# A change to a kernel

A Trainium2 kernel in raw Bass. Each change is traced through the code before it is run; then its result is given, and at the end why.

## The inputs

The reference program's inputs, by name, type and shape:

~~~text
L0_attn_x: float32 [4, 1024, 512]
L0_attn_Wq: float32 [512, 512]
L0_attn_Wk: float32 [512, 512]
L0_attn_Wv: float32 [512, 512]
L0_attn_Wo: float32 [512, 512]
L0_attn_rms_w: float32 [512]
L0_ffn_W_syn: float32 [2048, 512]
L0_ffn_b_syn: float32 [2048]
L0_ffn_W_out: float32 [512, 2048]
L0_ffn_b_out: float32 [512]
L0_ffn_gamma: float32 [512]
L0_ffn_beta: float32 [512]
~~~

## The kernel

This version passes the check below. Parts that the changes do not touch are left out, as marked.

~~~python
from contextlib import ExitStack
import concourse.bass as bass
from concourse import mybir
F32 = mybir.dt.float32
F16 = mybir.dt.float16
BF16 = mybir.dt.bfloat16
I32 = mybir.dt.int32
ALU = mybir.AluOpType
ACT = mybir.ActivationFunctionType
AX = mybir.AxisListType
PMAX = bass.bass_isa.ReduceOp.max
PADD = bass.bass_isa.ReduceOp.add
P = 128
E = 512
H, DH = 16, 32
HG = H // 4
N = 2048
KB = E // P
NB = N // P
TOPK = max(1, int(N * (1.0 - 0.9)))
# ... lines 21 to 26 stand in the diff
LN_EPS = 1e-5
RANKS = 32
AIM = 19.5
SEGS = 16
SEG = N // SEGS
# ... lines 32 to 35 left out
def build(nc, x, Wq, Wk, Wv, Wo, rms_w, W_syn, b_syn, W_out, b_out, gamma, beta,
          t_rot, t_dmask, t_qdec, t_kdec, t_rc, t_keep, t_ident, t_iota, out):
    ctx = ExitStack()
    with ctx:
        def sb(name, shape, dt):
            return ctx.enter_context(nc.sbuf_tensor(name, shape, dt))[:]
        def pb(name):
            return ctx.enter_context(nc.psum_tensor(name, [P, 512], F32))[:]
        def sem(name):
            return ctx.enter_context(nc.semaphore(name))
# ... lines 46 to 52 stand in the diff
        kdec = sb("kdec", [P, H], F32)
        rc = sb("rc", [P, CHUNKS, HG], F32)
# ... lines 55 to 61 stand in the diff
        bet = sb("bet", [P, E], F32)
        area1 = sb("area1", [P, 4 * N], F32)
        z = area1[:, 0:2 * N].rearrange("p (r n) -> p r n", r=2)
        masked = area1[:, 2 * N:3 * N]
# ... lines 66 to 71 stand in the diff
        Pr = sb("Pr", [P, 2, 4, P], F32)
        unused = Pr.rearrange("p r j c -> p (r j c)").bitcast(F16)
# ... lines 74 to 80 stand in the diff
        xhl = sb("xhl", [P, 2, E], F16)
        xT = sb("xT", [P, 2, 2 * KB, P], F16)
# ... lines 83 to 88 stand in the diff
        pair_b = sb("pair_b", [P, 2 * E], F32)
        y, o = pair_b[:, 0:E], pair_b[:, E:2 * E]
# ... lines 91 to 97 left out
        def col(name, n=1):
            k = names.setdefault(name, sum(m for m in widths.values()))
            widths.setdefault(name, n)
            return c[:, k:k + n]
# ... lines 102 to 108 stand in the diff
        ndh, off, vq = col("ndh"), col("off"), col("vq")
        gs, so, ppp = col("gs"), col("so"), col("ppp")
        scale_syn, scale_out = col("scale_syn"), col("scale_out")
        fb8 = col("fb8", 8)
        failint = sb("failint", [P, 1], I32)
        pc = sb("pc", [P, 64], F32)
# ... lines 115 to 120 stand in the diff
        syn_in = [woutT32[:, 0:N], woutT32[:, N:2 * N], area1[:, 0:N], area1[:, N:2 * N]]
        out_in = [area1[:, 3 * N:4 * N], area1[:, 3 * N:4 * N], syn_in[0], syn_in[1]]
        qkv_in = area2.rearrange("p (m b d) -> p m b d", m=3, b=KB)
        free_x, free_xn = (r[:, 3:5, :].rearrange("p a n -> p (a n)").bitcast(F16) for r in (xr, xn))
# ... lines 125 to 127 left out
        sbank = [pb("sbank0"), pb("sbank1"), pb("sbank2")]
        p_av, p_ffn, p_wo = pb("p_av"), pb("p_ffn"), pb("p_wo")
        SCORES = [1, 2, 0, 1]
# ... lines 131 to 144 stand in the diff
            "ffn_done", "y_ready", "yst", "rstdD_ready", "yg_ready", "out_ready", "out_stored", "seed", "passed")}
        block = ctx.enter_context(nc.Block())
# ... lines 147 to 152 left out
        def wait(eng, name, tile, per, n):
            value = tile.n * per + n
            if tile.known and value <= 0:
                return
            eng.wait_ge(S[name], value)
        def apart(eng):
            eng.sem_inc(S["passed"], 1)
        def slot(ring, t):
            return ring[:, bass.ds(t.n % RING, 1), :].rearrange("p a n -> p (a n)") if not t.known else ring[:, t.n % RING, :]
# ... lines 162 to 173 left out
        def _(sp):
            ws = W_syn.rearrange("(b p) d -> p b d", p=P)
            wt = W_out.rearrange("(b p) n -> p b n", p=P)
            def rows(vector, n):
                return vector.rearrange("(a n) -> a n", a=1).broadcast_to([P, n])
            def load(dst, src, name):
                sp.dma_start(dst, src).then_inc(S[name], 16)
            def load_x(n):
                load(xr[:, n, :], x[n * P:(n + 1) * P, :], f"x_loaded{n % 2}")
            def first_loads():
# ... lines 184 to 188 left out
                load(bs16, b_syn.rearrange("(p a) -> p a", p=P), "b_loaded")
            def second_loads():
                for q in range(4):
                    load(syn_in[q].rearrange("p (b d) -> p b d", d=E), ws[:, 4 * q:4 * q + 4, :], f"syn_loaded{q}")
                load(gb, rows(b_syn, N), "rows_loaded")
                load(gam, rows(gamma, E), "rows_loaded")
            def third_loads():
# ... lines 196 to 215 stand in the diff
            def step(sp, i, p):
                a, b, u, d = stage(i, p, 2), stage(i, p, 1), stage(i, p, -1), stage(i, p, -2)
# ... lines 218 to 263 left out
                if b:
                    if b.known and b.n == 0:
                        syn_transposes()
                    for m, name in enumerate(("qST", "kST")):
# ... lines 268 to 271 left out
                        sp.dma_start_transpose(qkst[:, m], qks[:, m].rearrange("p h a d -> p (h a d)")).then_inc(S[name], 16)
                    if b.known and b.n == 0:
                        fourth_loads()
                    if b.known and b.n == 1:
                        out_transpose(2, 2)
                        out_transpose(3, 2)
                        sp.wait_ge(S["out_sign"], 6)
# ... lines 279 to 283 left out
        def _(act):
            def sums(w, parts):
                for q in parts:
# ... lines 287 to 293 stand in the diff
                                         accum_out=pc[:, n:n + 1]).then_inc(S[f"{w}_abs"], 1)
            def sign(w, src, dst, thr):
                act.wait_ge(S[f"{w}_thr"], 1)
                nc.scalar.activation(dst, src, ACT.Sign, bias=thr, scale=BELOW).then_inc(S[f"{w}_sign"], 1)
            def qkv_sums(m):
# ... lines 299 to 301 left out
                nc.scalar.activation(signs_b, qkv_in[:, m].rearrange("p b d -> p (b d)"), ACT.Abs,
                                     accum_out=pc[:, 24 + m:25 + m]).then_inc(S["qkv_abs"], 1)
            def qkv_high(m):
                act.wait_ge(S["qkv_scale"], m + 1)
                nc.scalar.activation(wqkv[:, 0, :, m * E:(m + 1) * E], qkv_in[:, m], ACT.Copy,
                                     scale=pc[:, 36 + m:37 + m]).then_inc(S["qkv_whi"], 1)
            def step(act, i, p):
                a, b, t, u = stage(i, p, 2), stage(i, p, 1), stage(i, p, 0), stage(i, p, -1)
                tile0 = t and t.known and t.n == 0
                def qkv_out(b, m):
                    wait(act, "qkv_done", b, 3, m + 1)
                    if m == 0:
                        wait(act, "kv_done", b, 1, -1)
                        wait(act, "vd_ready", b, 1, -1)
                    dst = qk[:, b.par, m * E:(m + 1) * E] if m < 2 else v[:, b.par, :]
                    nc.scalar.activation(dst, proj[(b.par + m) % 2], ACT.Copy,
                                         scale=QS / (WS * XS)).then_inc(S["qkv_out"], 1)
# ... lines 319 to 321 left out
                if t:
# ... lines 323 to 325 left out
                    if tile0:
                        act.wait_ge(S["synT3"], 16)
                    nc.scalar.activation(unused, z[:, t.par, :], ACT.Sign, bias=nt0, accum_out=s1).then_inc(S["sum1"], 1)
                if u:
                    wait(act, "h_ready", u, 1, 1)
                    wait(act, "hiT", u, 16, 0)
# ... lines 332 to 337 stand in the diff
                        act.wait_ge(S["constants"], 5)
                    for j in range(4):
                        head = slice(DH * j, DH * j + DH)
                        nc.scalar.activation(stateD[head, :, head], state[head, :].rearrange("p (g e) -> p g e", g=HG),
                                             ACT.Copy).then_inc(S["stateD_ready"], 1)
                    wait(act, "nt_step", t, 5, 2)
                    nc.scalar.activation(unused, z[:, t.par, :], ACT.Sign, bias=nt1, accum_out=s2).then_inc(S["sum2"], 1)
                def high_x():
                    wait(act, "xn_ready", a, 1, 1)
                    wait(act, "xT_ready", a, 16, 0)
                    nc.scalar.activation(xhl[:, 0, :], slot(xn, a), ACT.Copy).then_inc(S["xh_ready"], 1)
# ... lines 349 to 362 left out
                if t:
                    wait(act, "nt_step", t, 5, 5)
                    nc.scalar.activation(unused, z[:, t.par, :], ACT.Sign, bias=nt2, scale=BELOW,
                                         accum_out=s3).then_inc(S["sum3"], 1)
                if b and b.known and b.n == 0:
                    sums("syn", (2,))
                    qkv_out(b, 1)
                    sums("syn", (3,))
                    qkv_out(b, 2)
                    sign("syn", syn_in[1], signs_b, syn_thr[1])
                    sign("syn", syn_in[1], syn_t[1], syn_thr[0])
                    qkv_out(Tile(0, 1), 0)
                    sign("syn", syn_in[3], signs_c, syn_thr[1])
                    qkv_out(Tile(0, 1), 1)
                    sign("syn", syn_in[3], syn_t[3], syn_thr[0])
                    qkv_out(Tile(0, 1), 2)
                elif tile0:
# ... lines 380 to 383 left out
                    qkv_out(b, 2)
                if t and t.known and t.n == 1:
# ... lines 386 to 392 stand in the diff
                        wait(act, "rot_step", b, 4, 4)
                        wait(act, "kST" if m else "qST", b, 16, 0)
                        src = qk[:, b.par, m * E:(m + 1) * E].rearrange("p (h d) -> p h d", h=H)
# ... lines 396 to 409 stand in the diff
                    act.wait_ge(S["synT0"], 16)
                    sign("out", out_in[2], out_t[2], out_thr[0])
                    act.wait_ge(S["synT1"], 16)
                    sign("out", out_in[3], hl[:, 1, :], out_thr[1])
                    sign("out", out_in[3], out_t[3], out_thr[0])
                    act.wait_ge(S["out_tern"], 1)
                    sign("out", out_in[1], signs_b, out_thr[1])
                    act.wait_ge(S["out_tern"], 2)
# ... lines 418 to 420 left out
        def _(pool):
            nc.gpsimd.memset(mhalf, -0.5).then_inc(S["constants"], 1)
            nc.gpsimd.memset(half, 0.5).then_inc(S["constants"], 1)
            nc.gpsimd.memset(ones, 1.0).then_inc(S["constants"], 1)
            nc.gpsimd.memset(state, 0.0).then_inc(S["constants"], 1)
            nc.gpsimd.memset(stateD.rearrange("p g c -> p (g c)"), 0.0).then_inc(S["constants"], 1)
            pool.wait_ge(S["constants"], 5)
            def across(dst, src, op, name):
                nc.gpsimd.partition_all_reduce(dst, src, P, op).then_inc(S[name], 1)
            def step(pool, i, p):
                a, b, t, u, d = (stage(i, p, k) for k in (2, 1, 0, -1, -2))
                if t:
                    wait(pool, "qkv_out", t, 3, 3)
                    wait(pool, "kv_done", t, 1, 0)
                    if t.known and t.n == 0:
                        pool.wait_ge(S["tables_loaded"], 6 * 16)
                        pool.wait_ge(S["syn_tern"], 4)
                    nc.gpsimd.tensor_tensor(vd.rearrange("p (h e) -> p h e", h=H),
                                            v[:, t.par, :].rearrange("p (h e) -> p h e", h=H),
# ... lines 440 to 446 stand in the diff
                    ch = t.n % CHUNKS
                    k = rc[:, ch, :] if t.known else rc[:, bass.ds(ch, 1), :].rearrange("p a g -> p (a g)")
                    nc.gpsimd.tensor_tensor(kvs.rearrange("p (g e) -> p g e", g=HG), state.rearrange("p (g e) -> p g e", g=HG),
                                            k.unsqueeze(2).to_broadcast([P, HG, DH]), ALU.mult).then_inc(S["kvs_ready"], 1)
                if a:
                    wait(pool, "ln_stat", a, 3, 3)
                    nc.gpsimd.tensor_tensor(rstd, ve, mhalf, ALU.pow).then_inc(S["rstd_ready"], 1)
# ... lines 454 to 459 left out
                if u and not (u.known and u.n == NT - 1):
# ... lines 461 to 464 left out
                    nc.gpsimd.tensor_tensor(hl[:, 1, :], masked, hl[:, 0, :], ALU.subtract).then_inc(S["lo_ready"], 1)
# ... lines 466 to 471 stand in the diff
                    nc.gpsimd.tensor_tensor(xhl[:, 1, :], slot(xn, a), xhl[:, 0, :], ALU.subtract).then_inc(S["xl_ready"], 1)
                    def biases(a):
                        wait(pool, "xl_ready", a, 1, 1)
                        apart(pool)
                        nc.gpsimd.tensor_tensor(slot(xn, a), slot(xn, a), boutx, ALU.add).then_inc(S["xnb_ready"], 1)
# ... lines 477 to 484 stand in the diff
                        biases(a)
                if b:
                    if b.known and b.n == 0:
# ... lines 488 to 498 stand in the diff
                        apart(pool)
                        nc.gpsimd.tensor_tensor(r4[:, :, a_], q4[:, :, 1 - a_, 0:8], sn,
                                                ALU.mult).then_inc(S["rot_step"], 1)
                    wait(pool, "rot_step", b, 4, 2)
                    apart(pool)
                    nc.gpsimd.tensor_tensor(q4[:, :, :, 0:8], q4[:, :, :, 0:8], cos, ALU.mult).then_inc(S["rot_step"], 1)
                    wait(pool, "rot_step", b, 4, 3)
                    nc.gpsimd.tensor_tensor(q4[:, :, :, 0:8], q4[:, :, :, 0:8], r4, ALU.add).then_inc(S["rot_step"], 1)
                    if b.known and b.n == 1:
                        pool.wait_ge(S["out_rows"], 1)
                        across(pc[:, 19:20], pc[:, 18:19], PADD, "out_sum")
                    for m in range(2):
                        wait(pool, "qk_hi", b, 2, m + 1)
                        nc.gpsimd.tensor_tensor(qks[:, m, :, 2 - m, :],
# ... lines 513 to 518 stand in the diff
                    wait(pool, "sq_ready", t, 1, 1)
                    nc.gpsimd.tensor_tensor(sq[:, 0:2, :], sq[:, 0:2, :], sq[:, 2:4, :], ALU.add).then_inc(S["sq_sum"], 1)
                    wait(pool, "sq_sum", t, 2, 1)
                    nc.gpsimd.tensor_tensor(sq[:, 0, :], sq[:, 0, :], sq[:, 1, :], ALU.add).then_inc(S["sq_sum"], 1)
                    wait(pool, "fail_ready", t, 1, 1)
                    apart(pool)
                    nc.gpsimd.partition_all_reduce(failint, fail, P, PMAX).then_inc(S["fail_all"], 1)
            run_steps(pool, step)
        @block.tensor
        def _(pe):
            after = {(1, 0): ("qkv_out", 2), (1, 1): ("qkv_out", 3), (0, 3): ("qkv_out", 6), (0, 4): ("qkv_out", 5),
                     (1, 3): ("z_out", 4), (1, 4): ("z_out", 3)}
            def step(pe, i, p):
                b, t, u, d = (stage(i, p, k) for k in (1, 0, -1, -2))
                def projection(b, n):
# ... lines 534 to 547 left out
                    if n < 3:
                        pairs = [(k + KB * l, wqkv[:, w, k, n * E:(n + 1) * E]) for k in range(KB)
                                 for l, w in ((0, 0), (0, 1), (1, 0))]
                    else:
                        pairs = [(k, wsynT[:, 4 * (n - 3):4 * (n - 2), k % KB, :]) for k in range(2 * KB)]
                    bank = proj[(b.par + n) % 2]
                    for m, (k, w) in enumerate(pairs):
                        last = nc.tensor.matmul(bank, xT[:, b.par, k, :], w, start=m == 0, stop=m == len(pairs) - 1)
                    last.then_inc(S["qkv_done" if n < 3 else "z_done"], 1)
                def scores(g):
# ... lines 558 to 567 left out
                    for j in range(4):
                        h = 4 * g + j
                        last = nc.tensor.matmul(sbank[SCORES[g]][:, j * P:(j + 1) * P], qkst[0:96, 1, h, :],
                                                qkst[0:96, 0, h, :], start=True, stop=True)
                    last.then_inc(S["scores_done"], 1)
                def values(g):
                    wait(pe, "P_ready", t, 4, g + 1)
                    for j in range(4):
                        h = 4 * g + j
                        last = nc.tensor.matmul(p_av[32 * j:32 * j + 32, g * P:(g + 1) * P],
# ... lines 578 to 580 left out
                def network(d):
# ... lines 582 to 586 left out
                    for k in range(2 * NB):
                        if k == NB:
                            wait(pe, "loT", d, 16, 16)
                        last = nc.tensor.matmul(p_ffn, hT[:, k, :], woutT[:, k % NB, :], start=k == 0,
# ... lines 591 to 594 left out
                def q_transposed():
                    wait(pe, "rot_step", t, 4, 4)
                    if t.known and t.n == 0:
                        pe.wait_ge(S["tables_loaded"], 6 * 16)
                        pe.wait_ge(S["constants"], 5)
                    wait(pe, "veR_ready", t, 1, 0)
                    for g in range(HG):
                        last = nc.tensor.transpose(sbank[0][:, g * P:(g + 1) * P],
                                                   qk[:, t.par, g * P:(g + 1) * P], ident)
                    last.then_inc(S["qT_done"], 1)
# ... lines 605 to 615 left out
                    for n in range(3):
                        projection(Tile(0, 1), n)
# ... lines 618 to 624 stand in the diff
                    last.then_inc(S["inter_done"], 1)
# ... lines 626 to 631 stand in the diff
                    scores(3)
                    values(0)
# ... lines 634 to 641 left out
                if t:
# ... lines 643 to 647 left out
                    for h in range(H):
                        g, j = h // 4, h % 4
                        last = nc.tensor.matmul(sbank[2][32 * j:32 * j + 32, g * DH:(g + 1) * DH],
                                                qk[:, t.par, E + h * DH:E + (h + 1) * DH],
                                                vd[:, h * DH:(h + 1) * DH], start=True, stop=True)
                    last.then_inc(S["kv_done"], 1)
                if b:
                    projection(b, 6)
# ... lines 656 to 668 stand in the diff
            done = [0]
            def then(ins):
                done[0] += 1
                ins.then_inc(S["seed"], 1)
                dve.wait_ge(S["seed"], done[0])
            def pow2(dst, src):
                then(nc.vector.tensor_scalar(dst.bitcast(I32), src.bitcast(I32), 0x7F800000, None, ALU.bitwise_and))
            def ternary(w, src, dst, scratch, thr):
                then(nc.vector.tensor_scalar(scratch, src, thr[0], 2.0, ALU.is_gt, ALU.mult))
                then(nc.vector.tensor_scalar(dst, src, thr[1], 2.0, ALU.is_lt, ALU.mult))
                nc.vector.tensor_tensor(dst, scratch, dst, ALU.subtract).then_inc(S[f"{w}_tern"], 1)
# ... lines 680 to 693 stand in the diff
                        biases()
                qkv_low(2)
                then(nc.vector.tensor_tensor(ppp, pc[:, 33:34], pc[:, 34:35], ALU.mult))
                then(nc.vector.tensor_tensor(ppp, ppp, pc[:, 35:36], ALU.mult))
                then(nc.vector.tensor_scalar(ppp, ppp, QS ** -3, None, ALU.mult))
            def qkv_low(m):
                dve.wait_ge(S["qkv_whi"], m + 1)
                dve.wait_ge(S["qkv_scale"], m + 1)
                nc.vector.scalar_tensor_tensor(wqkv[:, 1, :, m * E:(m + 1) * E], qkv_in[:, m], pc[:, 36 + m:37 + m],
                                               wqkv[:, 0, :, m * E:(m + 1) * E], ALU.mult,
                                               ALU.subtract).then_inc(S["qkv_wlo"], 1)
            def biases():
                dve.wait_ge(S["b_loaded"], 3 * 16)
# ... lines 707 to 710 left out
                nc.vector.tensor_tensor(pc[:, 40:41], pc[:, 40:41], pc[:, 42:43], ALU.max).then_inc(S["bsyn_max"], 1)
            def mean_abs(w, c0, c1, scale, thr):
                dve.wait_ge(S[f"{w}_abs"], 4)
                nc.vector.reduce_sum(pc[:, c1:c1 + 1], pc[:, c0:c0 + 4], AX.X).then_inc(S[f"{w}_rows"], 1)
# ... lines 715 to 734 left out
            def step(dve, i, p):
# ... lines 736 to 743 left out
                def z_chunk(n):
# ... lines 745 to 747 left out
                    nc.vector.scalar_tensor_tensor(z[:, b.par, n * 512:(n + 1) * 512], proj[(b.par + 3 + n) % 2], gs,
                                                   gb[:, n * 512:(n + 1) * 512], ALU.mult, ALU.add).then_inc(S["z_out"], 1)
# ... lines 750 to 755 stand in the diff
                    for n in range(4 * k, 4 * k + 4):
                        apart(dve)
                        nc.vector.max(cand[:, 0, 8 * n:8 * n + 8], masked[:, n * SEG:(n + 1) * SEG]).then_inc(S["seg_done"], 1)
                if u:
                    wait(dve, "kv_done", u, 1, 1)
                    wait(dve, "kvs_ready", u, 1, 1)
                    ch = u.n % CHUNKS
# ... lines 763 to 769 stand in the diff
                    with dve.If(missed > 0):
                        wait(dve, "seg_done", u, 16, 16)
# ... lines 772 to 789 left out
                    wait(dve, "guess_step", u, 1, 1)
                    nc.vector.scalar_tensor_tensor(nt0, nt0, 0.75, vq, ALU.mult, ALU.add).then_inc(S["guess_ready"], 1)
# ... lines 792 to 797 stand in the diff
                    dve.wait_ge(S[f"x_loaded{a.par}"], a.half * 16 + 16)
                    nc.vector.bn_stats(st6[:, 0, :], slot(xr, a)).then_inc(S["ln_stat"], 1)
# ... lines 800 to 803 left out
                    nc.vector.tensor_scalar(ve, mv[:, 1:2], LN_EPS, None, ALU.add).then_inc(S["ln_stat"], 1)
# ... lines 805 to 809 left out
                if t and t.known and t.n == 0:
                    then(nc.vector.bn_aggr(pc[:, 50:52], seed6))
                    nc.vector.tensor_scalar(pc[:, 52:53], pc[:, 51:52], 1e-30, None, ALU.max).then_inc(S["spread"], 1)
                    dve.wait_ge(S["spread_root"], 1)
                    then(nc.vector.tensor_scalar(ndh, pc[:, 55:56], -0.5 / 359.4, None, ALU.mult))
                    then(nc.vector.tensor_scalar(off, pc[:, 55:56], 0.5 / 359.4 * (N - 2 * (TOPK - AIM)), None, ALU.mult))
                    then(nc.vector.tensor_scalar(pc[:, 56:57], pc[:, 50:51], -1.0, None, ALU.mult))
                    nc.vector.scalar_tensor_tensor(nt0, pc[:, 55:56], -1.2816, pc[:, 56:57], ALU.mult,
# ... lines 818 to 829 stand in the diff
                        nc.vector.tensor_tensor(hl[:, 1, :], masked, hl[:, 0, :], ALU.subtract).then_inc(S["lo_ready"], 1)
                if t:
                    wait(dve, "guess_ready", t, 1, 1)
                    nc.vector.tensor_scalar(pre, nt0, off, None, ALU.subtract).then_inc(S["nt_step"], 1)
                    wait(dve, "sum1", t, 1, 1)
                    wait(dve, "nt_step", t, 5, 1)
                    nc.vector.tensor_scalar(nt1, s1, ndh, pre, ALU.mult, ALU.add).then_inc(S["nt_step"], 1)
# ... lines 837 to 846 left out
                if t:
# ... lines 848 to 850 left out
                    nc.vector.tensor_scalar(pre, nt1, off, None, ALU.subtract).then_inc(S["nt_step"], 1)
# ... lines 852 to 856 left out
                if d:
# ... lines 858 to 869 left out
                    nc.vector.tensor_scalar(veD, mvD[:, 1:2], 1.0 / (XS * XS), LN_EPS, ALU.mult, ALU.add).then_inc(S["yst"], 1)
                    nc.vector.scalar_tensor_tensor(y, y, mvD[:, 0:1], gam, ALU.subtract, ALU.mult).then_inc(S["yg_ready"], 1)
# ... lines 872 to 875 left out
                    wait(dve, "att_added", d, 1, 1)
                    nc.vector.scalar_tensor_tensor(o, y, rD, slot(xr, d), ALU.mult, ALU.add).then_inc(S["out_ready"], 1)
# ... lines 878 to 882 left out
                tile0 = t and t.known and t.n == 0
                if tile0:
                    dve.wait_ge(S["dmask_loaded"], 16)
# ... lines 886 to 888 left out
                    probs(1)
                    segments(0)
# ... lines 891 to 896 stand in the diff
                    probs(3)
                    if t.known and t.n == 1:
                        ternary_of_signs("out", out_t[0], signs_b, 8)
# ... lines 900 to 905 stand in the diff
                                                        ALU.mult))
                if t:
# ... lines 908 to 918 stand in the diff
                    z_chunk(3)
                if tile0:
                    ternary_of_signs("out", out_t[2], signs_b, 2)
                if t:
                    wait(dve, "sum3", t, 1, 1)
                    nc.vector.tensor_scalar(rank, s3, -0.5, TOPK - N / 2, ALU.mult, ALU.add).then_inc(S["top_step"], 1)
# ... lines 925 to 937 left out
                    nc.vector.scalar_tensor_tensor(sel, iota, rank, top, ALU.is_equal, ALU.mult,
                                                   accum_out=val).then_inc(S["top_step"], 1)
# ... lines 940 to 993 left out
~~~

## The check

Each version is built for the chip and then run in the instruction-level simulator with its race detector on. The run must end, and the outputs must be finite and agree with the reference within bounds. A version can fail by a data race, a semaphore race, a deadlock, NaN or inf, wrong values, a read of memory that it has not written, or a refusal by the build. The simulator fills memory that was never written with NaN and refuses most reads of bytes that still belong to an earlier tile.

## Change 1, to the kernel above

~~~diff
--- before.py
+++ after.py
@@ -21,6 +21,7 @@
 NT = 32
 CHUNKS = 8
 RING = 5
+AS = 256.0
 XS = 256.0
 WS = 2.0 ** 14
 QS = 32.0
@@ -46,7 +47,7 @@
         wqkv = sb("wqkv", [P, 2, KB, 3 * E], F16)
         wsynT = sb("wsynT", [P, NB, KB, P], F16)
         woutT = sb("woutT", [P, NB, E], F16)
-        wo = sb("wo", [P, KB, E], F32)
+        wo = sb("wo", [P, 2, KB, E], F16)
         rot = sb("rot", [P, CHUNKS, 3, 8], F32)
         dmask = sb("dmask", [P, H, P], F32)
         qdec = sb("qdec", [P, HG, P], F32)
@@ -55,7 +56,7 @@
         keep = sb("keep", [P, CHUNKS], F32)
         ident = sb("ident", [P, P], F32)
         iota = sb("iota", [P, RANKS], F32)
-        ones = sb("ones", [P, 1], F32)
+        ones = sb("ones", [P, P], F32)
         gb = sb("gb", [P, N], F32)
         boutx = sb("boutx", [P, E], F32)
         gam = sb("gam", [P, E], F32)
@@ -66,6 +67,7 @@
         hT = area1[:, 3 * N:4 * N].bitcast(F16).rearrange("p (b t) -> p b t", t=P)
         area2 = sb("area2", [P, 3 * KB * E], F32)
         qks = area2[:, 2048:4096].bitcast(F16).rearrange("p (m h a d) -> p m h a d", m=2, h=H, a=4)
+        rt = area2[:, 2048:4096].rearrange("p (h a d) -> p h a d", a=4, d=16)[:, :, 3, :]
         qkst = area2[:, 4096:6144].bitcast(F16).rearrange("p (m h c) -> p m h c", m=2, h=H)
         qk = area2[:, 0:2048].rearrange("p (r n) -> p r n", r=2)
         v = sb("v", [P, 2, E], F32)
@@ -74,7 +76,6 @@
         pair_c = sb("pair_c", [P, 2 * E], F32)
         qTd = pair_c[:, 0:E].rearrange("p (g c) -> p g c", g=HG)
         vd = pair_c[:, E:2 * E]
-        rt = sb("rt", [P, 2 * H * 16], F32)
         hl = sb("hl", [P, 2, N], F16)
         xr = sb("xr", [P, RING, E], F32)
         xn = sb("xn", [P, RING, E], F32)
@@ -83,6 +84,8 @@
         pair_a = sb("pair_a", [P, 2 * E], F32)
         aT = pair_a[:, 0:E].rearrange("p (g c) -> p g c", g=HG)
         sq = pair_a[:, E:2 * E].rearrange("p (g c) -> p g c", g=HG)
+        veR, rstdR = sq[:, 2, :], sq[:, 3, :]
+        ahl = sb("ahl", [P, 2, HG, P], F16)
         state = sb("state", [P, P], F32)
         stateD = sb("stateD", [P, HG, P], F32)
         kvs = sb("kvs", [P, P], F32)
@@ -102,7 +105,7 @@
         widths = {}
         mv, ve, rstd, r256 = col("mv", 2), col("ve"), col("rstd"), col("r256")
         mvD, veD, rstdD, rD = col("mvD", 2), col("veD"), col("rstdD"), col("rD")
-        veR, rstdR = col("veR"), col("rstdR")
+        wos = col("wos")
         mhalf, half = col("mhalf"), col("half")
         nt0, nt1, pre, nt2, t2 = (col(k) for k in ("nt0", "nt1", "pre", "nt2", "t2"))
         s1, s2, s3, rank, val, m8, fail, thr = (col(k) for k in ("s1", "s2", "s3", "rank", "val", "m8", "fail", "thr"))
@@ -115,6 +118,7 @@
         rmsw = sb("rmsw", [P, KB], F32)
         syn_thr, out_thr = (pc[:, 21:22], pc[:, 22:23]), (pc[:, 46:47], pc[:, 47:48])
         bs16 = sb("bs16", [P, N // P], F32)
+        wo_in = area1[:, 2 * N:3 * N].rearrange("p (b n) -> p b n", b=KB)
         halfrows = [m.bitcast(F16) for m in (pair_a, pair_b, pair_c)]
         signs_a, signs_b, signs_c = halfrows
         woutT32 = woutT.rearrange("p b n -> p (b n)").bitcast(F32)
@@ -131,14 +135,14 @@
         S = {k: sem(k) for k in (
             *(f"{w}_loaded{q}" for w in ("syn", "out") for q in range(4)), *(f"qkv_loaded{m}" for m in range(3)),
             *(f"{w}T{q}" for w in ("syn", "out") for q in range(4)),
-            "rot_loaded", "b_loaded", "rows_loaded", "tables_loaded", "dmask_loaded", "wo_loaded", "constants", "stack_zero",
+            "rot_loaded", "b_loaded", "rows_loaded", "tables_loaded", "dmask_loaded", "wo_loaded", "constants",
             "qkv_abs", "qkv_max", "qkv_scale", "qkv_whi", "qkv_wlo", "bsyn_max", "bsyn_all", "bout_ready",
             "syn_abs", "syn_rows", "syn_sum", "syn_thr", "syn_sign", "syn_tern",
-            "out_abs", "out_rows", "out_sum", "out_thr", "out_sign", "out_tern", "wo_ready", "spread", "spread_root",
+            "out_abs", "out_rows", "out_sum", "out_thr", "out_sign", "out_tern", "wo_scaled", "wo_abs", "wo_max", "wo_scale", "wo_hi", "wo_ready", "spread", "spread_root",
             "x_loaded0", "x_loaded1", "ln_stat", "rstd_ready", "r256_ready", "xn_ready", "xh_ready", "xl_ready", "xT_ready",
             "qkv_done", "z_done", "qkv_out", "z_out", "rot_step", "vd_ready", "beta_added", "xnb_ready",
             "qT_done", "qTd_ready", "qk_hi", "qk_lo", "qST", "kST", "scores_done", "P_ready", "inter_done", "av_done",
-            "aT_ready", "sq_ready", "kv_done", "ss_done", "veR_ready", "rstdR_ready", "wo_done", "att_added",
+            "aT_ready", "ah_ready", "al_ready", "sq_ready", "kv_done", "ss_done", "veR_ready", "rstdR_ready", "wo_done", "att_added",
             "sq_sum", "kvs_ready", "stateD_ready", "state_ready",
             "guess_step", "guess_ready", "sum1", "sum2", "sum3", "nt_step", "w_out", "seg_done", "top_step",
             "fail_ready", "fail_all", "general", "thr_ready", "h_ready", "hi_ready", "lo_ready", "hiT", "loT",
@@ -196,20 +200,21 @@
                 for dst, src in ((ident, t_ident), (qdec, t_qdec), (kdec, t_kdec), (rc, t_rc), (keep, t_keep),
                                  (iota, t_iota)):
                     load(dst, src, "tables_loaded")
-                load(out_in[0], wt[:, 0, :], "out_loaded0")
+                load(rmsw, rms_w, "wo_loaded")
+                load(wo_in, Wo.rearrange("(b p) n -> p b n", p=P), "wo_loaded")
             def syn_transposes():
                 for q in range(4):
                     sp.wait_ge(S["syn_tern"], q + 1)
                     sp.dma_start_transpose(wsynT[:, 4 * q:4 * q + 4].rearrange("p b k t -> p (b k) t"),
                                            syn_t[q]).then_inc(S[f"synT{q}"], 16)
+                    if q == 1:
+                        load(out_in[0], wt[:, 0, :], "out_loaded0")
             def fourth_loads():
                 for q in range(2, 4):
                     load(out_in[q], wt[:, q, :], f"out_loaded{q}")
                 load(dmask, t_dmask, "dmask_loaded")
                 sp.wait_ge(S["out_abs"], 1)
                 load(out_in[1], wt[:, 1, :], "out_loaded1")
-                load(rmsw, rms_w, "wo_loaded")
-                load(wo, Wo.rearrange("(b p) n -> p b n", p=P), "wo_loaded")
             def out_transpose(q, n):
                 sp.wait_ge(S["out_tern"], n)
                 sp.dma_start_transpose(woutT[:, :, q * P:(q + 1) * P], out_t[q]).then_inc(S[f"outT{q}"], 16)
@@ -287,7 +292,7 @@
                     act.wait_ge(S[f"{w}_loaded{q}"], 16)
                     n = 4 * (w == "out") + q
                     if w == "out":
-                        act.wait_ge(*(S["syn_tern"], 2) if q == 0 else (S["out_abs"], (2, 3, 1).index(q) + 1))
+                        act.wait_ge(*(S["wo_abs"], 1) if q == 0 else (S["out_abs"], (2, 3, 1).index(q) + 1))
                     else:
                         act.wait_ge(*(S["qkv_abs"], 3) if q == 0 else (S["syn_abs"], q))
                     nc.scalar.activation(signs_b, (out_in if w == "out" else syn_in)[q], ACT.Abs,
@@ -332,6 +337,10 @@
                     if u.known and u.n == 0:
                         act.wait_ge(S["outT2"], 16)
                     nc.scalar.activation(hl[:, 0, :], masked, ACT.Copy).then_inc(S["hi_ready"], 1)
+                if u:
+                    wait(act, "aT_ready", u, 1, 1)
+                    wait(act, "wo_done", u, 1, 0)
+                    nc.scalar.activation(ahl[:, 0], aT, ACT.Copy).then_inc(S["ah_ready"], 1)
                 if t:
                     wait(act, "state_ready", t, 1, 0)
                     if tile0:
@@ -386,7 +395,7 @@
                     act.wait_ge(S["out_loaded0"], 32)
                     act.wait_ge(S["out_tern"], 3)
                     sign("out", out_in[0], signs_b, out_thr[1])
-                    wait(act, "wo_done", t, 1, 0)
+                    act.wait_ge(S["al_ready"], 1)
                     sign("out", out_in[0], out_t[0], out_thr[0])
                 if b:
                     for m in range(2):
@@ -396,14 +405,18 @@
                         nc.scalar.activation(qks[:, m, :, 0:2 + m:1 + m, :], src.unsqueeze(2).to_broadcast([P, H, 2, DH]),
                                              ACT.Copy).then_inc(S["qk_hi"], 1)
                     if b.known and b.n == 0:
+                        act.wait_ge(S["wo_scaled"], 1)
+                        act.wait_ge(S["syn_tern"], 2)
+                        nc.scalar.activation(signs_b, wo_in.rearrange("p b n -> p (b n)"), ACT.Abs,
+                                             accum_out=pc[:, 60:61]).then_inc(S["wo_abs"], 1)
                         sums("out", (0,))
+                        act.wait_ge(S["wo_scale"], 1)
+                        nc.scalar.activation(wo[:, 0], wo_in, ACT.Copy, scale=pc[:, 63:64]).then_inc(S["wo_hi"], 1)
                 if t:
                     wait(act, "av_done", t, 4, 4)
-                    wait(act, "wo_done", t, 1, 0)
                     if t.known and t.n == 1:
                         act.wait_ge(S["outT0"], 16)
-                    nc.scalar.activation(aT.rearrange("p g c -> p (g c)"), p_av, ACT.Copy).then_inc(S["aT_ready"], 1)
-                    wait(act, "ss_done", t, 1, 0)
+                    wait(act, "aT_ready", t, 1, 0)
                     nc.scalar.activation(sq.rearrange("p g c -> p (g c)"), p_av, ACT.Square).then_inc(S["sq_ready"], 1)
                 if tile0:
                     sign("out", out_in[2], signs_b, out_thr[1])
@@ -440,7 +453,7 @@
                                             kdec.unsqueeze(2).to_broadcast([P, H, DH]), ALU.mult).then_inc(S["vd_ready"], 1)
                 if u:
                     wait(pool, "veR_ready", u, 1, 1)
-                    nc.gpsimd.tensor_tensor(rstdR, veR, mhalf, ALU.pow).then_inc(S["rstdR_ready"], 1)
+                    nc.gpsimd.tensor_tensor(rstdR, veR, mhalf.to_broadcast([P, P]), ALU.pow).then_inc(S["rstdR_ready"], 1)
                 if t:
                     wait(pool, "state_ready", t, 1, 0)
                     apart(pool)
@@ -466,6 +479,10 @@
                 if d:
                     wait(pool, "yst", d, 3, 3)
                     nc.gpsimd.tensor_tensor(rstdD, veD, mhalf, ALU.pow).then_inc(S["rstdD_ready"], 1)
+                if u:
+                    wait(pool, "ah_ready", u, 1, 1)
+                    wait(pool, "wo_done", u, 1, 0)
+                    nc.gpsimd.tensor_tensor(ahl[:, 1], aT, ahl[:, 0], ALU.subtract).then_inc(S["al_ready"], 1)
                 if a:
                     wait(pool, "xh_ready", a, 1, 1)
                     apart(pool)
@@ -477,8 +494,6 @@
                         apart(pool)
                         nc.gpsimd.tensor_tensor(slot(xr, a), slot(xr, a), bet, ALU.add).then_inc(S["beta_added"], 1)
                     if a.known and a.n == 1:
-                        pool.wait_ge(S["qkv_wlo"], 3)
-                        nc.gpsimd.memset(qks[:, :, :, 3, :], 0.0).then_inc(S["stack_zero"], 1)
                         pool.wait_ge(S["bout_ready"], 1)
                         biases(Tile(0, 0))
                     if not (a.known and a.n == 0):
@@ -488,11 +503,14 @@
                         pool.wait_ge(S["syn_rows"], 1)
                         across(pc[:, 17:18], pc[:, 16:17], PADD, "syn_sum")
                         pool.wait_ge(S["rot_loaded"], 16)
+                        pool.wait_ge(S["qkv_wlo"], 3)
                     wait(pool, "qkv_out", b, 3, 2)
+                    wait(pool, "qST", b, 16, 0)
+                    wait(pool, "kST", b, 16, 0)
                     ch = b.n % CHUNKS
                     trig = (rot[:, bass.ds(ch, 1)].rearrange("p a f e -> p (a f) e") if not b.known else rot[:, ch])
                     q4 = qk[:, b.par, :].rearrange("p (h a e) -> p h a e", a=2, e=16)
-                    r4 = rt.rearrange("p (h a e) -> p h a e", a=2, e=8)
+                    r4 = rt.rearrange("p h (a e) -> p h a e", a=2)
                     cos = trig[:, 0, :].unsqueeze(1).unsqueeze(1).to_broadcast([P, 2 * H, 2, 8])
                     for a_ in range(2):
                         sn = trig[:, 1 + a_, :].unsqueeze(1).to_broadcast([P, 2 * H, 8])
@@ -513,6 +531,8 @@
                                                 qk[:, b.par, m * E:(m + 1) * E].rearrange("p (h d) -> p h d", h=H),
                                                 qks[:, m, :, 0, :], ALU.subtract).then_inc(S["qk_lo"], 1)
                     if b.known and b.n == 0:
+                        pool.wait_ge(S["wo_abs"], 1)
+                        across(pc[:, 61:62], pc[:, 60:61], PMAX, "wo_max")
                         pool.wait_ge(S["spread"], 1)
                         nc.gpsimd.tensor_tensor(pc[:, 55:56], pc[:, 52:53], half, ALU.pow).then_inc(S["spread_root"], 1)
                 if t:
@@ -618,7 +638,7 @@
                 if t:
                     wait(pe, "qTd_ready", t, 1, 1)
                     wait(pe, "stateD_ready", t, 4, 4)
-                    wait(pe, "sq_ready", t, 1, 0)
+                    wait(pe, "aT_ready", t, 1, 0)
                     for g in range(HG):
                         last = nc.tensor.matmul(p_av[:, g * P:(g + 1) * P], stateD[:, g, :], qTd[:, g, :],
                                                 start=g == 0, stop=False, skip_group_check=True)
@@ -626,6 +646,16 @@
                     scores(0)
                     scores(1)
                     scores(2)
+                if u:
+                    wait(pe, "ah_ready", u, 1, 1)
+                    wait(pe, "al_ready", u, 1, 1)
+                    wait(pe, "att_added", u, 1, 0)
+                    if u.known and u.n == 0:
+                        pe.wait_ge(S["wo_ready"], 1)
+                    pairs = [(l, w, g) for g in range(HG) for l, w in ((0, 0), (0, 1), (1, 0))]
+                    for m, (l, w, g) in enumerate(pairs):
+                        last = nc.tensor.matmul(p_wo, ahl[:, l, g, :], wo[:, w, g, :], start=m == 0, stop=m == len(pairs) - 1)
+                    last.then_inc(S["wo_done"], 1)
                 if b:
                     projection(b, 3)
                 if t:
@@ -656,13 +686,7 @@
                 if t:
                     wait(pe, "sq_sum", t, 2, 2)
                     wait(pe, "P_ready", t, 4, 3)
-                    nc.tensor.matmul(sbank[0][:, 0:1], sq[:, 0, :], ones, start=True, stop=True).then_inc(S["ss_done"], 1)
-                    wait(pe, "att_added", t, 1, 0)
-                    if t.known and t.n == 0:
-                        pe.wait_ge(S["wo_ready"], 1)
-                    for g in range(HG):
-                        last = nc.tensor.matmul(p_wo, aT[:, g, :], wo[:, g, :], start=g == 0, stop=g == HG - 1)
-                    last.then_inc(S["wo_done"], 1)
+                    nc.tensor.matmul(sbank[0][:, 0:P], ones, sq[:, 0, :], start=True, stop=True).then_inc(S["ss_done"], 1)
             run_steps(pe, step)
         @block.vector
         def _(dve):
@@ -680,14 +704,15 @@
             def ternary_of_signs(w, dst, other, n):
                 dve.wait_ge(S[f"{w}_sign"], n)
                 nc.vector.tensor_tensor(dst, dst, other, ALU.add).then_inc(S[f"{w}_tern"], 1)
+            def factor(bound, power, scale, name):
+                then(nc.vector.tensor_scalar(bound, bound, 1e-30, None, ALU.max))
+                pow2(power, bound)
+                then(nc.vector.reciprocal(scale, power))
+                nc.vector.tensor_scalar(scale, scale, WS, None, ALU.mult).then_inc(S[name], 1)
             def qkv_weights():
                 for m in range(3):
                     dve.wait_ge(S["qkv_max"], m + 1)
-                    then(nc.vector.tensor_scalar(pc[:, 27 + m:28 + m], pc[:, 27 + m:28 + m], 1e-30, None, ALU.max))
-                    pow2(pc[:, 33 + m:34 + m], pc[:, 27 + m:28 + m])
-                    then(nc.vector.reciprocal(pc[:, 36 + m:37 + m], pc[:, 33 + m:34 + m]))
-                    nc.vector.tensor_scalar(pc[:, 36 + m:37 + m], pc[:, 36 + m:37 + m], WS, None,
-                                            ALU.mult).then_inc(S["qkv_scale"], 1)
+                    factor(pc[:, 27 + m:28 + m], pc[:, 33 + m:34 + m], pc[:, 36 + m:37 + m], "qkv_scale")
                     if m:
                         qkv_low(m - 1)
                     if m == 1:
@@ -750,6 +775,14 @@
                     if b.known and b.n == 0:
                         wait(dve, "z_out", b, 4, n + 1)
                         then(nc.vector.bn_stats(seed6[:, n, :], z[:, 0, n * 512:(n + 1) * 512]))
+                        if n == 2:
+                            dve.wait_ge(S["wo_max"], 1)
+                            factor(pc[:, 61:62], pc[:, 62:63], pc[:, 63:64], "wo_scale")
+                def attention_added():
+                    wait(dve, "wo_done", u, 1, 1)
+                    wait(dve, "beta_added", u, 1, 1)
+                    nc.vector.scalar_tensor_tensor(slot(xr, u), p_wo, wos, slot(xr, u), ALU.mult,
+                                                   ALU.add).then_inc(S["att_added"], 1)
                 def segments(k):
                     wait(dve, "w_out", t, 1, 1)
                     wait(dve, "top_step", t, 12, 0)
@@ -763,7 +796,7 @@
                     kp = keep[:, bass.ds(ch, 1)] if not u.known else keep[:, ch:ch + 1]
                     nc.vector.scalar_tensor_tensor(state, sbank[2][:, 0:P], kp, kvs, ALU.mult, ALU.add).then_inc(S["state_ready"], 1)
                     wait(dve, "ss_done", u, 1, 1)
-                    nc.vector.tensor_scalar(veR, sbank[0][:, 0:1], 1.0 / E, LN_EPS, ALU.mult, ALU.add).then_inc(S["veR_ready"], 1)
+                    nc.vector.tensor_scalar(veR, sbank[0][:, 0:P], 1.0 / E, LN_EPS, ALU.mult, ALU.add).then_inc(S["veR_ready"], 1)
                     wait(dve, "fail_all", u, 1, 1)
                     apart(dve)
                     missed = dve.value_load(failint[0:1, 0:1])
@@ -792,6 +825,13 @@
                     wait(dve, "thr_ready", u, 1, 1)
                     nc.vector.scalar_tensor_tensor(masked, z[:, u.par, :], thr, z[:, u.par, :], ALU.is_ge,
                                                    ALU.mult).then_inc(S["h_ready"], 1)
+                if u:
+                    wait(dve, "rstdR_ready", u, 1, 1)
+                    wait(dve, "al_ready", u, 1, 0)
+                    wait(dve, "ah_ready", u, 1, 0)
+                    nc.vector.scalar_tensor_tensor(aT, p_av.rearrange("p (g c) -> p g c", g=HG), AS,
+                                                   rstdR.unsqueeze(1).to_broadcast([P, HG, P]), ALU.mult,
+                                                   ALU.mult).then_inc(S["aT_ready"], 1)
                 if t and t.known and t.n == 1:
                     ternary_of_signs("out", out_t[1], signs_b, 6)
                 if a:
@@ -818,12 +858,11 @@
                                                    ALU.add).then_inc(S["guess_ready"], 1)
                     dve.wait_ge(S["tables_loaded"], 6 * 16)
                     q_decayed()
+                    dve.wait_ge(S["wo_hi"], 1)
+                    nc.vector.scalar_tensor_tensor(wo[:, 1], wo_in, pc[:, 63:64], wo[:, 0], ALU.mult,
+                                                   ALU.subtract).then_inc(S["wo_ready"], 1)
+                    then(nc.vector.tensor_scalar(wos, pc[:, 62:63], 1.0 / (WS * AS), None, ALU.mult))
                 if u:
-                    wait(dve, "wo_done", u, 1, 1)
-                    wait(dve, "rstdR_ready", u, 1, 1)
-                    wait(dve, "beta_added", u, 1, 1)
-                    nc.vector.scalar_tensor_tensor(slot(xr, u), p_wo, rstdR, slot(xr, u), ALU.mult,
-                                                   ALU.add).then_inc(S["att_added"], 1)
                     if u.known and u.n == NT - 1:
                         wait(dve, "hi_ready", u, 1, 1)
                         wait(dve, "loT", u, 16, 0)
@@ -891,6 +930,10 @@
                 if b:
                     if b.known and b.n == 0:
                         syn_weights()
+                        dve.wait_ge(S["wo_loaded"], 2 * 16)
+                        for k in range(KB):
+                            last = nc.vector.tensor_scalar(wo_in[:, k, :], wo_in[:, k, :], rmsw[:, k:k + 1], None, ALU.mult)
+                        last.then_inc(S["wo_scaled"], 1)
                     z_chunk(0)
                 if t:
                     probs(2)
@@ -900,6 +943,8 @@
                     segments(1)
                 if b:
                     z_chunk(1)
+                if u:
+                    attention_added()
                 if tile0:
                     mean_abs("out", 4, 18, scale_out, out_thr)
                     then(nc.vector.scalar_tensor_tensor(so, scale_out, 0.5 * XS / 16384.0, pc[:, 43:44], ALU.mult,
@@ -908,11 +953,6 @@
                     segments(2)
                 if b:
                     z_chunk(2)
-                if tile0:
-                    dve.wait_ge(S["wo_loaded"], 2 * 16)
-                    for k in range(KB):
-                        last = nc.vector.tensor_scalar(wo[:, k, :], wo[:, k, :], rmsw[:, k:k + 1], None, ALU.mult)
-                    last.then_inc(S["wo_ready"], 1)
                 if t:
                     segments(3)
                 if b:
~~~

### Trace

1. The hunks, in order.
- `AS = 256.0` is new. `wo` becomes f16 [P,2,KB,E], still 8192 B. `ones` becomes [P,P].
- `rt` moves into slot 3 of `qks` (area2). `veR`, `rstdR` become `sq[:,2]`, `sq[:,3]`. `ahl` (2048 B) and `wos` are new.
- `wo_in` is area1[2N:3N], the bytes of `masked`.
- Semaphores: `stack_zero` goes; `wo_scaled`, `wo_abs`, `wo_max`, `wo_scale`, `wo_hi`, `ah_ready`, `al_ready` come.
- SP: Wo loads move to `third_loads`; the first `out_in[0]` load moves into `syn_transposes`.
- ACT: |Wo| sum into pc 60, Wo high part, attention high part; `sq` no longer follows an ACT copy to `aT`.
- Pool: [P,P] pow, attention low part, no memset, waits on `qST`/`kST`, reduction to pc 61.
- PE: `ss` becomes a [P,P] result in sbank[0]; Wo uses 12 f16 matmuls one step later.
- DVE: `factor`, `aT`, Wo scaling and low part, and a moved `attention_added`.

2. Does the new `rt` match slot 3? 2048 fp32 words split as 32×4×16; `qks` is 2×16×4×32 f16, so slot 3 is 32 f16, or 16 words, for each of 32 heads. It matches. `r4` is [P,32,2,8], so `r4[:, :, a_]` is [P,32,8], the shape of `sn`.

3. Can rotation overwrite bytes that a transpose still reads? Pool waits `qST` and `kST` at (b,16,0), the previous tile's full counts. At b=0 the region is `qkv_in[:,1]`; `pool.wait_ge(S["qkv_wlo"], 3)` follows the last DVE low-part read, and those waited for the high parts. The last reader of `rt` is the add behind `rot_step` 3, and the add raises `rot_step` to 4; ACT waits for 4 before the high stack, so the later `qk_lo` follows. The exact SP waits stand in the omitted lines 268 to 271.

4. Is slot 3's content used? The transpose carries it to rows 96..127 of `qkst`. Scores read `qkst[0:96...]`, so arithmetic never sees it. However, fp32 products read as f16 will include NaN bit patterns in the low halves. Would a transpose moving them be objected to? The bytes are written and the values are discarded. The Trainium skill does not say how a DMA treats such patterns; a finiteness check on the move remains a risk that the lines do not settle.

5. Is `wo_in` overwritten early? At b=0 DVE scales it in place after `wo_loaded` 32. ACT sums it after `wo_scaled`, and makes the high part after `wo_scale`. At t=0 DVE waits `wo_hi` and makes the low part before the first `nt_step`. `masked` for tile 0 is a threshold product, so its write should follow; the line is omitted. The `h_ready` write is a step later. At load time no printed line uses area1[2N:3N].

6. Startup cycle? DVE at b=0: `syn_weights`, `wo_scaled`, chunks 0 and 1, then chunk 2 waits `wo_max`. Pool waits `wo_abs` after `qk_lo`; ACT gives `wo_abs` after `qk_hi`, `wo_scaled` and `syn_tern` 2, none behind `wo_max`. ACT then needs `out_loaded0`, issued by SP after `syn_tern` 2, and `wo_scale`, from chunk 2. PE needs the syn transposes and earlier `qkv_out`, which ACT has already given. No cycle appears. `signs_b` is released by `syn_tern` 2, and the out sum waits `wo_abs` 1.

7. `sq`, `veR`, `rstdR`. For tile n: ACT square, two Pool sums, PE `ss_done`, DVE `veR` into sq[:,2], Pool `rstdR` into sq[:,3], DVE `aT`. The first sum, the last reader of the old slots 2 and 3, completes before `ss_done`. The next square waits `aT_ready` (t,1,0): 0 at tile 0, 1 at tile 1, 31 at tile 31. That covers `rstdR`'s read, and through the chain `sq[:,0]`'s read by PE.

8. `p_av`. PE's `inter` for tile 1 waits `aT_ready` 1, after DVE's read; ACT's square precedes that by the same chain. No two engines share the bank at once. sbank[0] now takes 128 columns; `P_ready` 3 releases scores 2, and the next `q_transposed` waits `veR_ready`. The ones matmul sums channels over partitions and repeats each token's sum on all rows, so `rstdR` runs along the token columns of `aT`. Broadcasting over g is right.

9. `aT` and `ahl`. DVE overwrites `aT` only after the previous `al_ready` and `ah_ready`. Both `ahl` writers wait the previous `wo_done`. At t.n==1 ACT waits `al_ready` 1 before `out_t[0]`; if that is `signs_a`, tile 0's `aT`, `rstdR` and `sq` are all finished, since `al_ready` follows `ah_ready` and `aT_ready`. The `outT0` wait still precedes tile 1's square, which precedes tile 1's `aT`.

10. Steady-state order. In a middle step PE waits `al_ready` (u). Pool reaches that subtraction after `yst` (d,3,3), which depends on DVE's LN of `p_ffn` and so on `network(d)`. If `network(d)` stood behind the Wo block on PE, this would be a cycle. Its call is in omitted lines, so this cannot be decided. ACT's high part precedes sum2, and waits only for `aT_ready` and a past `wo_done`. DVE's `attention_added` comes after `z_chunk(1)`, whose projection follows Wo on PE. `d` next step needs `att_added` (d,1,1), already issued. With u=31 and no t, all these blocks still run.

11. Values. |Wo|·2^14/pow2 stays below 2^15, since the bound is a row sum. A normalised row is at most sqrt(512)≈22.6, times 256 about 5800, under the f16 maximum. `wos` = pow2/(2^14·256) undoes both. High×high, high×low and low×high leave about 2^-22 error. `pairs` applies (l,w) = (0,0),(0,1),(1,0), one start and one stop over 12.

12. Legality and space. No GpSimd operand is in PSUM; the pow exponent is a broadcast [P,1]. Growth is 508 B of `ones`, and 2048 B of `ahl` less 2048 B of `rt`: about +508 B. The printed tensors from `wqkv` to `pair_b`, with `ones`, come to 210016 B; `pc`, `bs16`, `rmsw` and `failint` add 340 B, giving 210356 B of about 208 KiB. The remaining small tensors are omitted, so the total cannot be closed.

13. No fault follows from the printed lines. The riskiest new access is `rt` inside the transposed stack, closed for order by `wait(pool, "kST", b, 16, 0)` with its `qST` twin and for value by `qkst[0:96...]`. Left open are a finiteness check on that transpose, the place of `network(d)`, and the space margin. A pass is the likelier forecast.

Verdict before the run: it passes the check (chance of passing: 69 in 100).

### Result

The version produced NaN or inf.

~~~text
NonfiniteError: area2 has 981 nan elements, 0.3742218017578125%
~~~

## Trying a fix

Step 4 names this fault. 981 of 262144 elements, 0.3742%, fit one `qks[:, m]` transpose of 128 x 2048 f16 in `area2`. Its slot 3 holds fp32 `rt` products. It needs zeros again; `rt` fits slot 0, which `qk_hi` rewrites after `rot_step` 4.

~~~diff
--- before.py
+++ after.py
@@ -68,5 +68,5 @@
         area2 = sb("area2", [P, 3 * KB * E], F32)
         qks = area2[:, 2048:4096].bitcast(F16).rearrange("p (m h a d) -> p m h a d", m=2, h=H, a=4)
-        rt = area2[:, 2048:4096].rearrange("p (h a d) -> p h a d", a=4, d=16)[:, :, 3, :]
+        rt = area2[:, 2048:4096].rearrange("p (h a d) -> p h a d", a=4, d=16)[:, :, 0, :]
         qkst = area2[:, 4096:6144].bitcast(F16).rearrange("p (m h c) -> p m h c", m=2, h=H)
         qk = area2[:, 0:2048].rearrange("p (r n) -> p r n", r=2)
@@ -136,5 +136,5 @@
             *(f"{w}_loaded{q}" for w in ("syn", "out") for q in range(4)), *(f"qkv_loaded{m}" for m in range(3)),
             *(f"{w}T{q}" for w in ("syn", "out") for q in range(4)),
-            "rot_loaded", "b_loaded", "rows_loaded", "tables_loaded", "dmask_loaded", "wo_loaded", "constants",
+            "rot_loaded", "b_loaded", "rows_loaded", "tables_loaded", "dmask_loaded", "wo_loaded", "constants", "stack_zero",
             "qkv_abs", "qkv_max", "qkv_scale", "qkv_whi", "qkv_wlo", "bsyn_max", "bsyn_all", "bout_ready",
             "syn_abs", "syn_rows", "syn_sum", "syn_thr", "syn_sign", "syn_tern",
@@ -505,4 +505,6 @@
                         pool.wait_ge(S["rot_loaded"], 16)
                         pool.wait_ge(S["qkv_wlo"], 3)
+                        nc.gpsimd.memset(qks[:, :, :, 3, :], 0.0).then_inc(S["stack_zero"], 1)
+                        pool.wait_ge(S["stack_zero"], 1)
                     wait(pool, "qkv_out", b, 3, 2)
                     wait(pool, "qST", b, 16, 0)
~~~

Slot 3 is zeroed once after the last read of `qkv_in[:, 1]` and is never written again. Slot 0 holds `rt` only until `rot_step` 4, then `qk_hi` fills it for both m before `qk_lo` and the transposes. No SBUF bytes are added, and one semaphore returns. The completed memset precedes every later Pool increment. The left risk is a second fault behind the NaN, in the f16 Wo path or in the place of `network(d)`. Chance of passing: 82 in 100.

The patched version passed the check.

The pass confirms that the shared bytes can stay: `rt` in slot 0, slot 3 zeroed. The two edits were not tested apart, and the version was not run on a chip. The patch removes the NaN patterns that the check refused and keeps the saving of a separate `rt`. The bytes that it zeroes reach no score, so by the code the outputs are the same and only the check is quieted. One phrase of the forecast is false, "for both m before `qk_lo`": `wait(pool, "qk_hi", b, 2, m + 1)` lets the first `qk_lo` follow m=0 alone. "It needs zeros again" is too strong: any finite values in slot 3 would do. The SP waits before the two transposes stand in lines 268 to 271, which are left out, so the order of `qk_hi` and of the memset before the transposes is not read from the printed lines.

## Why change 1 failed

Here the check refused non-finite elements in an accessed view, even though arithmetic never uses them. The message names `area2` and no instruction; that the view is a transpose operand is inferred from its size. Before the change, a separate `rt` and `nc.gpsimd.memset(qks[:, :, :, 3, :], 0.0)` kept the unused slot at zero.

On a chip (not run) the patterns land in rows 96 to 127 of `qkst`, while the score matmuls read `qkst[0:96, ...]`. By the code only the checker objects.

The trace in hindsight. Step 4 found the exact place, then left "a finiteness check on the move" as a risk not settled, and step 13 forecast a pass by resting the value question on `qkst[0:96...]`. That slice protects the scores, not the transpose, whose operand `qks[:, m]` includes slot 3. What was assumed is that discarded values probably would not count, although the check names NaN or inf as a failure and the diff deletes a memset that kept that slot finite. Step 4 had already granted the NaN patterns, so a count alone would not have settled whether the check looks at the move. It does fit the message: there are 32768 low halves in each transpose, of which near-random bits give about a thousand NaN patterns. The opening of step 13, "No fault follows from the printed lines", was false for the same reason.

The order argument of step 3 concerns races and is not contradicted; the patched version keeps its `qST` and `kST` waits. Recounted, the sums of step 12, 210016 and 210356 B, are right. The trace named no second fault, and the pass showed none behind this one.

To carry over. When fp32 scratch is laid over part of an f16 tensor, list every instruction that reads any of those bytes as f16, DMA transposes included, and ask whether a low half can have an all-ones exponent, since one is enough for the check to refuse a read such as this DMA transpose's. A later slice that skips those rows protects the result but not a finiteness check on the move.
